# A change to a kernel

A Trainium2 kernel in Tile. Each change is traced through the code before it is run; then its result is given, and at the end why.

## The inputs

From the reference program:

~~~python
kernel_name = 'mk_conv_preact_d2_conv_nchw32_5b27bc'
~~~

The reference program's inputs, by name, type and shape:

~~~text
x: float32 [8, 32, 128, 128]
L0_conv_dct_w: float32 [256, 8, 1, 1]
L0_conv_w1: float32 [256, 256, 1, 1]
L0_conv_w2: float32 [256, 1, 3, 3]
L0_conv_w3: float32 [256, 256, 1, 1]
L0_conv_w4: float32 [256, 1, 3, 3]
L0_conv_w5: float32 [256, 256, 1, 1]
L0_conv_w6: float32 [256, 1, 3, 3]
L0_conv_inv_dct_w: float32 [256, 8, 1, 1]
L0_conv_agg_w: float32 [32, 256, 1, 1]
L1_conv_kernel: float32 [5, 5]
~~~

## The kernel

This version passes the check below. Parts that the changes do not touch are left out, as marked.

~~~python
from collections import deque
from contextlib import ExitStack
import concourse.bass as bass
import concourse.tile as tile
from concourse import mybir
from concourse._compat import with_exitstack
F32 = mybir.dt.float32
BF16 = mybir.dt.bfloat16
U32 = mybir.dt.uint32
AF = mybir.ActivationFunctionType
ALU = mybir.AluOpType
ORDERED = {mybir.EngineType.PE, mybir.EngineType.DVE, mybir.EngineType.Activation}
P = 128
C, K, H, W = 32, 8, 128, 128
CK = C * K
NO = 25
R = 8
NS = H // R
TW = 12
NT = 11
QW = TW + 4
HR = 38
HX = W + 4
SR = 6
EPS = 1e-5
C_ID = 2
C_B = 132
C_G = C_B + 152
C_G2 = C_G + 128
C_M32 = C_G2 + 32
C_M16 = C_M32 + 32
C_Q = C_M16 + 16
C_BASE = C_Q + 1
C_N = C_BASE + 4
# ... lines 35 to 51 left out
):
    nc = tc.nc
    NB = x.shape[0]
    const = ctx.enter_context(tc.tile_pool(name="const", bufs=1))
    keep = ctx.enter_context(tc.tile_pool(name="keep", bufs=1))
    xnp = ctx.enter_context(tc.tile_pool(name="xn", bufs=1))
    work = ctx.enter_context(tc.tile_pool(name="work", bufs=2))
    dram = ctx.enter_context(
        tc.tile_pool(name="dram", bufs=2, space=bass.MemoryType.DRAM)
    )
    ps_x = ctx.enter_context(
        tc.tile_pool(name="ps_x", bufs=5, space=bass.MemoryType.PSUM)
    )
    ps_d = ctx.enter_context(
        tc.tile_pool(name="ps_d", bufs=1, space=bass.MemoryType.PSUM)
    )
    def load_image(b, *engines):
        xn = xnp.tile([P, HR, HX], F32, name=f"xn_{b}", tag="xn")
        for rg in range(4):
            engine = engines[rg % len(engines)]
            s = slice(C * rg, C * (rg + 1))
            lo = 32 * rg - 3
            a, z = max(lo, 0), min(lo + HR, H)
            engine.dma_start(xn[s, a - lo : z - lo, 2 : 2 + W], x[b, :, a:z, :])
            for r in range(HR):
                y = lo + r
                if y < 0 or y >= H:
                    y = min(max(y, 0), H - 1)
                    engine.dma_start(
                        xn[s, r : r + 1, 2 : 2 + W], x[b, :, y : y + 1, :]
                    )
        return xn
    first = load_image(0, nc.scalar, nc.sync)
    cst = const.tile([P, C_N], F32, name="cst")
    nc.sync.dma_start(cst, consts)
    ident = cst[:, C_ID : C_ID + P]
    lw1 = const.tile([P, 2, CK], F32, name="lw1")
    lw3 = const.tile([P, 2, CK], F32, name="lw3")
    lw5 = const.tile([P, 2, CK], F32, name="lw5")
    ldct = const.tile([P, 2, 64], F32, name="ldct")
    lagg = const.tile([P, 2, C], F32, name="lagg")
    dwd = const.tile([P, 3, 2, 4, 3, C], F32, name="dwd")
    tb = [const.tile([P, 4, 4, W], F32, name=f"t{i}") for i in range(3)]
    tv = [const.tile([P, R + 2, W + 2], F32, name=f"tv{i}") for i in range(3)]
    for t in tv:
        nc.gpsimd.memset(t, 0.0)
    dwv = const.tile([P, 3, 9], F32, name="dwv")
    for n, w in enumerate((w2, w4, w6)):
        nc.sync.dma_start(dwv[:, n], w[P:CK].rearrange("p o a b -> p (o a b)"))
    band = const.tile([P, 5, P], F32, name="band")
    kb = const.tile([P, 25], F32, name="kb")
    ones = const.tile([C, P], F32, name="ones")
    nc.gpsimd.memset(ones, 1.0)
    neg = const.tile([P, 60], F32, name="neg")
    nc.vector.memset(neg, 0.0)
    nc.vector.tensor_copy(neg[:, 28:32], cst[:, C_B + 24 : C_B + 24 + P : 32])
    nplace = const.tile([P, 1], F32, name="nplace")
    nc.vector.tensor_scalar(nplace, cst[:, C_Q : C_Q + 1], -1.0, None, op0=ALU.mult)
    inner = const.tile([P, 2], F32, name="inner")
    for i in range(2):
        nc.vector.tensor_reduce(
            inner[:, i : i + 1],
            cst[:, C_M32 + 3 * i : C_M32 + C : 4],
            axis=mybir.AxisListType.X,
            op=ALU.add,
        )
    nc.vector.tensor_scalar(inner, inner, -1.0, 1.0, op0=ALU.mult, op1=ALU.add)
    with tc.tile_pool(name="setup", bufs=1) as sp:
        dwt = sp.tile([P, 3, 4, 9], F32, name="dwt")
        for n, w in enumerate((w2, w4, w6)):
# ... lines 122 to 127 left out
            for u in range(2):
                for dy in range(3):
                    s = slice(C * (u + dy), C * (u + dy + 1))
                    nc.gpsimd.tensor_tensor(
                        dwd[s, n, u],
                        cst[s, C_M32 : C_M32 + C]
                        .unsqueeze(1)
                        .unsqueeze(1)
                        .to_broadcast([C, 4, 3, C]),
                        dwt[s, n, :, 3 * dy : 3 * dy + 3].unsqueeze(3).to_broadcast([C, 4, 3, C]),
                        ALU.mult,
                    )
    xbp = ctx.enter_context(tc.tile_pool(name="xb", bufs=2))
    accp = ctx.enter_context(tc.tile_pool(name="acc", bufs=1))
    ps_dw = ctx.enter_context(
        tc.tile_pool(name="ps_dw", bufs=1, space=bass.MemoryType.PSUM)
    )
    dsum = keep.tile([P, R + 2, W + 2], F32, name="dsum")
    nc.gpsimd.memset(dsum, 0.0)
    held = set()
    xtd, xbd, idxd, x1d, stats = {}, {}, {}, {}, {}
    queues = {"D": deque(), "A": deque(), "P": deque(), "Q": deque()}
    PAIR = 1.95
    pairs = [0]
    now = [0]
    def push(task):
        want = next(task, None)
        if want:
            which, cost, *wait = want
            queues[which].append((cost, task, now[0] + (wait[0] if wait else 0)))
    def run(which, credit=1e9):
        q, took = queues[which], 0.0
        for _ in range(len(q) if which != "D" else 1000):
            i = next(
                (
                    i
                    for i, (c, _, at) in enumerate(q)
                    if at <= now[0] and (c != PAIR or pairs[0] < 2)
                ),
                None,
            )
            if i is None or took >= credit:
                break
            cost, task, _ = q[i]
            del q[i]
            took += cost
            pairs[0] += cost == PAIR
            push(task)
        if which == "Q":
            pairs[0] = 0
        return took
    def inverse_std(dst, var, tmp):
        nc.vector.tensor_scalar(tmp, var, EPS, None, op0=ALU.add)
        yield "A", 0
        nc.scalar.activation(tmp, tmp, AF.Sqrt)
        yield "D", 0.1
        nc.vector.reciprocal(dst, tmp)
    def group_stats(mv, name):
        lhsT = cst[:, C_G : C_G + P]
        mr = work.tile([P, 2], F32, name=f"mr_{name}", tag="mr")
        tmp = work.tile([P, 2], F32, name=f"tmp_{name}", tag="stmp")
        yield "P", 0
        pm = ps_x.tile([P, 512], F32, name=f"pm_{name}", tag="x")
        nc.tensor.matmul(pm[:, 0:1], lhsT, mv[:, 0:1], start=True, stop=True)
        nc.scalar.copy(mr[:, 0:1], pm[:, 0:1])
        yield "D", 0.3
        nc.vector.tensor_sub(tmp[:, 0:1], mv[:, 0:1], mr[:, 0:1])
# ... lines 195 to 198 left out
        pv = ps_x.tile([P, 512], F32, name=f"pv_{name}", tag="x")
# ... lines 200 to 204 left out
    def weights():
        natural, kc = {}, None
        for i, (name, w) in enumerate((("w1", w1), ("w3", w3), ("w5", w5))):
            t = accp.tile([P, 2, R * W // 2], F32, name=f"nat_{name}", tag=f"acc{i + 1}0")
# ... lines 209 to 212 left out
        kc = accp.tile([P, 2, R * W // 2], F32, name="w1_kc", tag="acc31")
# ... lines 214 to 219 left out
        for name, dst in (("w1", lw1), ("w3", lw3), ("w5", lw5)):
            for g in range(2):
                yield "P", 0
                ps = ps_x.tile([P, 512], F32, name=f"ps_{name}_{g}", tag="x")
# ... lines 224 to 230 left out
    def mixes():
        dq = work.tile([P, 2, K], F32, name="dq", tag="dq", bufs=1)
# ... lines 233 to 238 left out
        m8 = work.tile([P, 8], F32, name="m8", tag="m16", bufs=1)
        yield "D", 1.0, 10
        nc.vector.tensor_reduce(
            m8,
            cst[:, C_M32 : C_M32 + C].rearrange("p (a c) -> p c a", c=8),
            axis=mybir.AxisListType.X,
            op=ALU.add,
        )
        for m in range(2):
            nc.vector.tensor_tensor(
                ldct[:, m].rearrange("p (c i) -> p c i", i=K),
                m8.unsqueeze(2).to_broadcast([P, 8, K]),
                dq[:, m].unsqueeze(1).to_broadcast([P, 8, K]),
                ALU.mult,
            )
        iv = work.tile([P, 2, K], F32, name="iv", tag="iv", bufs=1)
        nc.sync.dma_start(iv, inv_w.rearrange("(m p) k a b -> p m (k a b)", p=P))
        ag = work.tile([C, CK], F32, name="ag", tag="xr")
        nc.sync.dma_start(ag, agg_w.rearrange("c i a b -> c (i a b)"))
        for m in range(2):
            yield "D", 0.5
            ib = work.tile([P, P], F32, name=f"ib_{m}", tag="xm")
            nc.vector.tensor_tensor(
                ib.rearrange("p (c k) -> p c k", k=K),
                cst[:, C_M16 : C_M16 + 16].unsqueeze(2).to_broadcast([P, 16, K]),
                iv[:, m].unsqueeze(1).to_broadcast([P, 16, K]),
                ALU.mult,
            )
            yield "P", 0
            ps = ps_x.tile([P, 512], F32, name=f"ps_ag_{m}", tag="x")[:, :C]
            nc.tensor.transpose(ps, ag[:, m * P : (m + 1) * P], ident[:C, :C])
            agt = work.tile([P, C], F32, name=f"agt_{m}", tag="agt")
            nc.scalar.copy(agt, ps)
            yield "P", 0
            ps2 = ps_x.tile([P, 512], F32, name=f"ps_ia_{m}", tag="x")[:, :C]
            nc.tensor.matmul(ps2, ib, agt, start=True, stop=True)
            nc.scalar.copy(lagg[:, m], ps2)
    def bands():
        nc.sync.dma_start(kb, k5.rearrange("a b -> (a b)").partition_broadcast(P))
        for dx in range(5):
            yield "D", 1.8
            nc.vector.tensor_scalar(
                band[:, dx], cst[:, 0:P], kb[:, dx : dx + 1], None, op0=ALU.mult
            )
            for i in range(1, 5):
                nc.vector.scalar_tensor_tensor(
                    band[:, dx],
                    cst[:, i : i + P],
                    kb[:, 5 * i + dx : 5 * i + dx + 1],
                    band[:, dx],
                    op0=ALU.mult,
                    op1=ALU.add,
                )
    def prep(b):
        xn = load_image(b, nc.gpsimd) if b else first
        yield "P", 0
        yield "D", 5.5
        st = work.tile([P, 8, 6], F32, name=f"st_{b}", tag="st")
        for i in range(8):
            nc.vector.bn_stats(
                st[:, i], xn[:, 3 + 4 * i : 7 + 4 * i, 2 : 2 + W]
            )
        mv = work.tile([P, 2], F32, name=f"mv_{b}", tag="mv")
        nc.vector.bn_aggr(mv, st.rearrange("p a b -> p (a b)"))
        yield "A", 0
        nc.scalar.copy(xn[:, :, 0:2], xn[:, :, 2:3].to_broadcast([P, HR, 2]))
        nc.scalar.copy(
            xn[:, :, 2 + W :], xn[:, :, 1 + W : 2 + W].to_broadcast([P, HR, 2])
        )
        mr = yield from group_stats(mv, f"a{b}")
        nc.vector.tensor_scalar(
            xn, xn, mr[:, 0:1], mr[:, 1:2], op0=ALU.subtract, op1=ALU.mult
        )
        push(sources(b, xn))
        idx = work.tile([P, 4, 8, K, 4], U32, name=f"idx_{b}", tag="idx", bufs=1)
        sq = dram.tile([NO // 2, 4, HR - 2, HX], F32, name=f"sq_{b}", tag="sq")
        for i in range((HR - 2) // SR):
            pd = ps_d.tile([P, SR // 2, HX], F32, name=f"pd_{b}_{i}", tag="pd")
            for aa in ((2, 4), (0, 0), (1, 1), (3, 2), (4, 3), (5, 5)):
                yield "D", PAIR
                push(squares(b, i, pd, xn, aa, sq, idx))
    def sources(b, xn):
        xl = dram.tile([H, W, C], F32, name=f"xl_{b}", tag="xl")
        for r in range(0, 32, 4):
            yield "P", 0
            pt = ps_x.tile([P, 4, P], F32, name=f"px_{b}_{r}", tag="x")
            for q in range(4):
                nc.tensor.transpose(pt[:, q], xn[:, 3 + r + q, 2 : 2 + W], ident)
            xs = work.tile([P, 4, P], F32, name=f"xs_{b}_{r}", tag="ct")
            nc.scalar.copy(xs, pt)
            for q in range(4):
                nc.gpsimd.dma_start(
                    xl.rearrange("(g r) x c -> r x g c", g=4)[r + q],
                    xs[:, q].rearrange("p (g c) -> p g c", c=C),
                )
        xt = xtd[b] = dram.tile([H, QW, NT, C], F32, name=f"xtd_{b}", tag="xtd")
        for j in range(QW):
            ta, tz = (1 if j < 2 else 0), (NT if j < 10 else NT - 1)
            xa = TW * ta + j - 2
            nc.gpsimd.dma_start(
                xt[:, j, ta:tz], xl[:, xa : xa + TW * (tz - ta - 1) + 1 : TW]
            )
        for ja, jz, t, at in ((0, 2, 0, 0), (10, QW, NT - 1, W - 1)):
            nc.gpsimd.dma_start(
                xt[:, ja:jz, t], xl[:, at : at + 1].to_broadcast([H, jz - ja, C])
            )
    def squares(b, i, pd, xn, aa, sq, idx):
        r0 = SR * i
        ds = []
        for e in range(2):
            o = 13 + 2 * aa[e] + e
            dy, dx = o // 5 - 2, o % 5 - 2
            ca, cz = max(0, -dx), min(HX, HX - dx)
            df = work.tile([P, SR, HX], F32, name=f"df_{b}_{i}_{o}", tag="df", bufs=4)
            nc.vector.tensor_sub(
                df[:, :, ca:cz],
                xn[:, r0 : r0 + SR, ca:cz],
                xn[:, r0 + dy : r0 + dy + SR, ca + dx : cz + dx],
            )
            ds.append((df, ca, cz))
        yield "A", 0
        for df, ca, cz in ds:
            nc.scalar.activation(df[:, :, ca:cz], df[:, :, ca:cz], AF.Square)
        yield "Q", 0
        for e in range(2):
            for h in range(2):
                df, ca, cz = ds[e]
                j = 2 * e + h
                nc.tensor.matmul(
                    pd[C * j : C * (j + 1), :, ca:cz],
                    neg[:, 28 - 4 * aa[e] : 60 - 4 * aa[e]],
                    df[:, SR // 2 * h : SR // 2 * (h + 1), ca:cz],
                    start=aa[0] == 2,
                    stop=aa[0] == 5,
                    skip_group_check=True,
                )
        if aa[0] < 5:
            return
        sm = work.tile([P, SR // 2, HX], F32, name=f"sm_{b}_{i}", tag="sm", bufs=1)
        nc.scalar.copy(sm, pd)
        for e in range(2):
            for h in range(2):
                j = 2 * e + h
                nc.gpsimd.dma_start(
                    sq[e::2, :, r0 + SR // 2 * h : r0 + SR // 2 * (h + 1)].rearrange(
                        "o g r x -> o g (r x)"
                    ),
                    sm[C * j : C * j + 24].rearrange("p r x -> p (r x)"),
                )
        q = {1: 0, 3: 1, 4: 2, 5: 3}.get(i)
        if q is not None:
            push(costs(b, q, sq, idx))
    def costs(b, i, sq, idx):
        yield "A", 0, 2
        while held:
            yield "A", 0, 1
        held.add(b)
        nc.gpsimd.dma_start(
            dsum[52:100, :, 1 : 1 + W],
# ... lines 398 to 407 left out
        v = work.tile([P, R, W + 2], F32, name=f"v_{b}_{i}", tag="v", bufs=1)
# ... lines 409 to 411 left out
        if i == 0:
            nc.vector.scalar_tensor_tensor(
                v[:, 0], dsum[:, 0], inner[:, 0:1], dsum[:, 1], op0=ALU.mult, op1=ALU.add
            )
        r1 = R - 1 if i == 3 else R
        nc.vector.tensor_add(v[:, :r1], v[:, :r1], dsum[:, 2 : 2 + r1])
        if i == 3:
            nc.vector.scalar_tensor_tensor(
                v[:, r1], dsum[:, R + 1], inner[:, 1:2], v[:, r1], op0=ALU.mult, op1=ALU.add
            )
        nc.vector.tensor_add(cost, v[:, :, 0:W], v[:, :, 1 : 1 + W])
        nc.vector.tensor_add(cost, cost, v[:, :, 2 : 2 + W])
        for h in range(0, R, 4):
            yield "P", 0
            pt = ps_x.tile([P, 4, P], F32, name=f"pt_{b}_{i}_{h}", tag="x")
            for q in range(4):
                nc.tensor.transpose(pt[:, q], cost[:, h + q], ident)
            if h:
                held.clear()
            ct = work.tile([P, 4, P], F32, name=f"ct_{b}_{i}_{h}", tag="ct")
            nc.scalar.copy(ct[:, :, 0 : 4 * NO], pt[:, :, 0 : 4 * NO])
            mx = work.tile([P, 16, K], F32, name=f"mx_{b}_{i}_{h}", tag="mx")
            for q in range(4):
                yield "D", 1.85
                y = 8 * i + h + q
                for rg in range(4):
                    c25 = ct[:, q, rg : rg + 4 * NO - 3 : 4]
                    nc.vector.max(mx[:, 4 * q + rg], c25)
                    nc.vector.max_index(
                        idx[:, rg, y // 4, :, y % 4], mx[:, 4 * q + rg], c25
                    )
        push(places(b, idx, i))
    def places(b, idx, i):
        if i == 0:
            idxd[b] = dram.tile([4, 8, K * 4, W], BF16, name=f"idxd_{b}", tag="idxd")
        yield "D", 2.6
        oc = work.tile([P, R, W + 2], F32, name=f"oc_{b}_{i}", tag="v", bufs=1)
        oc = oc.rearrange("p r w -> p (r w)")
        o, ct = oc[:, 0:256], oc[:, 256:512]
        nc.vector.tensor_copy(
            o.rearrange("p (g z) -> p g z", g=4),
            idx[:, :, 2 * i : 2 * i + 2].rearrange("p g s k y -> p g (s k y)"),
        )
        nc.vector.tensor_scalar(ct, o, 5.0, None, op0=ALU.is_ge)
        for lim in (10.0, 15.0, 20.0):
            nc.vector.scalar_tensor_tensor(ct, o, lim, ct, op0=ALU.is_ge, op1=ALU.add)
        nc.vector.scalar_tensor_tensor(o, ct, float(QW - 5), o, op0=ALU.mult, op1=ALU.add)
        o3 = o.rearrange("p (s y) -> p s y", y=4)
        nc.vector.tensor_tensor(
            o3,
            o3,
            cst[:, C_BASE : C_BASE + 4].unsqueeze(1).to_broadcast([P, 64, 4]),
            ALU.add,
        )
        yield "P", 0
        for h in range(2):
            pt = ps_x.tile([P, 512], F32, name=f"pi_{b}_{i}_{h}", tag="x")
            nc.tensor.transpose(pt[:, :P], o[:, h * P : (h + 1) * P], ident)
            li = work.tile([P, P], BF16, name=f"li_{b}_{i}_{h}", tag="li")
            nc.scalar.copy(li, pt[:, :P])
            nc.gpsimd.dma_start(
                idxd[b][2 * h : 2 * h + 2, 2 * i : 2 * i + 2].rearrange("g s k x -> g (s k) x"),
                li,
            )
        ready.add((b, i))
        if i == 3:
            ready.add(b)
    ready = set()
    xbs, xts, ibs, selss = {}, {}, {}, {}
    def gather_load(b, s4, g):
        if g == 0:
            xt = xts[b, s4] = work.tile([P, NT, C], F32, name=f"xt_{b}_{s4}", tag="xt", bufs=3)
            ys = [min(max(4 * s4 - 2 + r, 0), H - 1) for r in range(8)]
            if ys[7] - ys[0] == 7:
                nc.gpsimd.dma_start(
                    xt.rearrange("p t c -> p (t c)"),
                    xtd[b][ys[0] : ys[0] + 8].rearrange("r x t c -> (r x) (t c)"),
                )
            else:
                for r, y in enumerate(ys):
                    nc.gpsimd.dma_start(
                        xt[QW * r : QW * (r + 1)].rearrange("p t c -> p (t c)"),
                        xtd[b][y].rearrange("x t c -> x (t c)"),
                    )
        for k2 in range(2):
            ib = work.tile(
                [P, 2, 4, W], BF16, name=f"ib_{b}_{s4}_{g}_{k2}", tag="ib", bufs=5
            )
            k0 = 4 * g + 2 * k2
            nc.gpsimd.dma_start(
                ib.rearrange("p k y x -> p (k y x)"),
                idxd[b][s4 // 8, s4 % 8, 4 * k0 : 4 * k0 + 8]
                .rearrange("k x -> (k x)")
                .partition_broadcast(P),
            )
            ibs[b, s4, g, k2] = ib
    def gather_select(b, s4, g, k2=(0, 1)):
        for k2 in k2:
            sel = work.tile(
                [P, 2, 4, W], F32, name=f"sel_{b}_{s4}_{g}_{k2}", tag="sel", bufs=4
            )
            ib = ibs.pop((b, s4, g, k2))
            nc.scalar.activation(ib, ib, AF.Square, bias=nplace)
            nc.scalar.activation(sel, ib, AF.Relu, scale=-1.0, bias=1.0)
            selss[b, s4, g, k2] = sel
    def gather_pixels(b, s4, g):
        n, h = s4 // 2, s4 % 2
        if h == 0 and g == 0:
            xbs[b, n] = xbp.tile([P, 2, R, W], F32, name=f"xb_{b}_{n}", tag="xb")
        xb, xt = xbs[b, n], xts[b, s4]
        sels = [selss.pop((b, s4, g, k2)) for k2 in range(2)]
        pg = ps_x.tile([P, 4, W], F32, name=f"pg_{b}_{s4}_{g}", tag="x")
        for t in range(NT):
            xa, xz = TW * t, min(TW * (t + 1), W)
            for j in range(4):
                nc.tensor.matmul(
                    pg[C * j : C * (j + 1), :, xa:xz],
                    xt[:, t],
                    sels[j // 2][:, j % 2, :, xa:xz],
                    start=True,
                    stop=True,
                )
        nc.scalar.copy(xb[:, g, 4 * h : 4 * h + 4], pg)
        if h == 1 and g == 1:
            nc.gpsimd.dma_start(xbd[b][:, :, R * n : R * (n + 1)], xb)
    def rows_before_t(i, b, n):
        t = tb[i - 1]
        if n < NS:
            nc.sync.dma_start(t[0:64, :, 0], t[64:P, :, 3])
        else:
            nc.gpsimd.memset(t[0:64, :, 0], 0.0)
    def rows_before_v(i, b, n):
        v = tv[i - 1]
        if n < NS:
            nc.sync.dma_start(v[:, 0:2], v[:, R : R + 2])
        else:
            nc.gpsimd.memset(v[:, 0 : i + 1], 0.0)
    def pointwise_v(i, b, n, lhsT, src):
        v = tv[i - 1]
        if n == NS:
            nc.gpsimd.memset(v[:, i + 1 : 6], 0.0)
        r0, r1 = (i - 1 if n == 0 else 0), (R if n < NS else i - 1)
        for h in range(0, r1, 4):
            hr = min(4, r1 - h)
            ps = ps_x.tile([P, 4, W], F32, name=f"pv{i}_{b}_{n}_{h}", tag="x")
            for g in range(2):
                nc.tensor.matmul(
                    ps[:, :hr],
                    lhsT[:, g, P:CK],
# ... lines 561 to 564 left out
            a = max(h, r0)
            nc.scalar.copy(v[:, 2 + a : 2 + h + hr, 1 : 1 + W], ps[:, a - h : hr])
    def pointwise_t(i, b, n, lhsT, src):
        t = tb[i - 1]
        nb = 2 if n < NS else 1
        nr = 4 if n < NS else i - 1
        if n == NS and i == 1:
            nc.gpsimd.memset(t[:, :, 2], 0.0)
        else:
            for q in range(2):
                ps = ps_x.tile([P, 2, 2, W], F32, name=f"p{i}_{b}_{n}_{q}", tag="x")
                for e in range(2):
                    s = slice(C * (2 * q + e), C * (2 * q + e + 1))
                    for g in range(2):
                        rows = src(g)
                        for r in range(nr):
                            nc.tensor.matmul(
                                ps[C * r : C * (r + 1), e, :nb],
                                lhsT[:, g, s],
                                rows[:, r : r + 4 * nb - 3 : 4],
                                start=g == 0,
                                stop=g == 1,
                            )
                nc.scalar.copy(
                    t[: C * nr, 2 * q : 2 * q + 2, 2 : 2 + nb], ps[: C * nr, :, :nb]
                )
            for r in range(i - 1) if n == 0 else range(i - 1, 4) if n == NS else ():
                nc.gpsimd.memset(t[C * r : C * (r + 1), :, 2], 0.0)
        nc.sync.dma_start(t[64:P, :, 0:nb], t[0:64, :, 2 : 2 + nb])
        if nb == 2:
            nc.sync.dma_start(t[0:64, :, 1], t[64:P, :, 2])
    def depthwise_v(i, b, n):
        v = tv[i - 1]
        nr = R if n < NS else i
        out_ = accp.tile([P, R, W], F32, name=f"acc{i}_{b}_{n}_1", tag=f"acc{i}1")
        acc = out_[:, :nr]
        for k, (dy, dx) in enumerate(
            ((1, 1), (0, 0), (0, 1), (0, 2), (1, 0), (1, 2), (2, 0), (2, 1), (2, 2))
        ):
            tap = dwv[:, i - 1, 3 * dy + dx : 3 * dy + dx + 1]
            rows = v[:, dy : dy + nr, dx : dx + W]
            if k == 0:
                nc.scalar.activation(acc, rows, AF.Copy, scale=tap)
                yield out_
            else:
                nc.vector.scalar_tensor_tensor(
                    acc, rows, tap, acc, op0=ALU.mult, op1=ALU.add
                )
        yield
# ... lines 614 to 616 left out
    def depthwise_t(i, b, n):
        t = tb[i - 1].rearrange("p q (h k) w -> p q h k w", k=2)
        nb = 2 if n < NS else 1
        pt = [
            ps_dw.tile([P, 2, 2, W], F32, name=f"pw{i}_{b}_{n}_{u}", tag=f"dw{u}")
# ... lines 622 to 624 left out
        parts = ((1, 2), (0, 1)) if i != 2 and n < NS else ((0, 2),)
# ... lines 626 to 640 left out
        acc = accp.tile([P, R, W], F32, name=f"acc{i}_{b}_{n}_0", tag=f"acc{i}0")
        rows = acc.rearrange("p (k e) w -> p e k w", e=4)
# ... lines 643 to 649 left out
    def final_load(b, n):
# ... lines 651 to 654 left out
        xr = work.tile([P, 2 * W], F32, name=f"xr_{b}_{n}", tag="xr")
        xr = xr[:, : nr * nw].rearrange("p (r w) -> p r w", w=nw)
# ... lines 657 to 662 left out
        xf = xbp.tile([P, 2, R, W], F32, name=f"xf_{b}_{n}", tag="xf", bufs=1)
# ... lines 664 to 672 left out
    def final_dct(b, n, acc, xf, j0, j1):
        for r0 in range(0, R, 4):
            a, z = max(r0, j0), min(r0 + 4, j1)
            if a >= z:
                continue
            pc = [
                ps_x.tile([P, 4, W], F32, name=f"pc_{b}_{n}_{m}_{r0}", tag="x") for m in range(2)
            ]
            for h in range(2):
                for m in range(2):
                    o = 64 * ((h + m + 1) % 2)
                    nc.tensor.matmul(
                        pc[m][o : o + 64, : z - a],
                        ldct[64 * h : 64 * h + 64, m],
                        xf[64 * h : 64 * h + 64, m, a:z],
                        start=True,
                        stop=True,
                    )
            for m in range(2):
                nc.vector.tensor_mul(acc[m][:, a:z], acc[m][:, a:z], pc[m][:, : z - a])
    def final_add(b, n, acc, xr, j0, j1):
        ya = R * n - 3 + j0
        whole = j1 - j0 == R
        nr, nw = (2, W) if whole else (j1 - j0, C)
        pa = ps_x.tile([P, 512], F32, name=f"pa_{b}_{n}", tag="x")
        pa = pa[:, : nr * nw].rearrange("p (r w) -> p r w", w=nw)
        for m in range(2):
            for j in range(4):
                ra = 2 * j if whole else j0
                xa = 0 if whole else C * j
                nc.tensor.matmul(
                    pa[C * j : C * (j + 1)],
                    lagg[:, m],
                    acc[m][:, ra : ra + nr, xa : xa + nw],
                    start=m == 0,
                    stop=m == 1,
                )
        yield
        nc.vector.tensor_add(xr, xr, pa)
        nc.vector.bn_stats(stats[b][:, n], xr)
        for j in range(4):
            ra = ya + 2 * j if whole else ya
            xa = 0 if whole else C * j
            nc.gpsimd.dma_start(
                x1d[b][:, ra : ra + nr, xa : xa + nw], xr[C * j : C * (j + 1)]
            )
    def layer1(b):
        yield "D", 0.2
        mv = work.tile([P, 2], F32, name=f"mv1_{b}", tag="mv1")
        nc.vector.bn_aggr(mv, stats[b].rearrange("p a b -> p (a b)"))
        mr = yield from group_stats(mv, f"b{b}")
        dg = work.tile([C, 2, C], F32, name=f"dg_{b}", tag="dg")
# ... lines 725 to 729 left out
        pb = ps_x.tile([P, 512], F32, name=f"pb_{b}", tag="x")
# ... lines 731 to 733 left out
        bc = work.tile([P, 2, C], F32, name=f"bc_{b}", tag="bc")
        nc.scalar.copy(bc.rearrange("p a b -> p (a b)"), pb[:, : 2 * C])
        last = b == NB - 1
        if last:
            ends = xnp.tile([P, HR, HX], F32, name="ends", tag="xn")
# ... lines 739 to 741 left out
        def load(c):
            if last:
                m = work.tile([P, 2, 4, W], F32, name=f"xo_{c}", tag="sel", bufs=4)
                t = [ends[:, c // 4], ends[:, c // 4 + 1], m[:, 0], m[:, 1]]
            else:
                t = [
                    work.tile([P, 4, W], F32, name=f"{name}_{b}_{c}_{e}", tag=name)
# ... lines 749 to 758 left out
        def normalise(c):
            t = xys[c]
            for e in range(2):
                for i in range(4):
                    nc.vector.tensor_scalar(
                        t[3 - 2 * e][:, i],
                        t[e][:, i],
                        bc[:, 0, c + 4 * e + i : c + 4 * e + i + 1],
                        bc[:, 1, c + 4 * e + i : c + 4 * e + i + 1],
                        op0=ALU.subtract,
                        op1=ALU.mult,
                    )
        for c in range(0, C if last else 8, 8):
            load(c)
        push(middle(b, mr))
        for c in range(0, C, 8):
# ... lines 775 to 778 left out
            ps = [
                ps_x.tile([P, 4, W], F32, name=f"p5_{b}_{c}_{e}", tag="x") for e in range(2)
            ]
            t = xys.pop(c)
            for k, dx in enumerate((0, -2, -1, 1, 2)):
                xa, xz = max(0, -dx), min(W, W - dx)
                for h in range(2):
                    for e in range(2):
                        r, o = 64 * h, 64 * ((h + e) % 2)
                        nc.tensor.matmul(
                            ps[e][o : o + 64, :, xa:xz],
                            band[r : r + 64, dx + 2, r : r + 64],
                            t[3 - 2 * e][r : r + 64, :, xa + dx : xz + dx],
                            start=k == 0,
                            stop=k == 4,
                        )
            yield "D", 3.6 if last else 1.6
            if last and c + 8 < C:
                normalise(c + 8)
            for e in range(2):
                y = t[2 * e]
                nc.vector.tensor_add(y, y, ps[e])
                for a, z in ((0, 62), (66, P)):
# ... lines 802 to 804 left out
                    )
            if c + 8 < C and not last:
                yield "A", 0, 1
                load(c + 8)
        done.add((b, 0))
    def middle(b, mr):
        df = work.tile([P, SR, HX], F32, name=f"mid_{b}", tag="mid", bufs=1)
# ... lines 812 to 820 left out
        nc.vector.tensor_scalar(
# ... lines 822 to 825 left out
            op0=ALU.subtract,
            op1=ALU.mult,
        )
        for dy in range(5):
            if dy in (2, 4):
                yield "D", 2.0
            for dx in range(5):
                nc.vector.scalar_tensor_tensor(
# ... lines 834 to 836 left out
                    acc,
                    op0=ALU.mult,
                    op1=ALU.add,
                )
        for r in range(4):
            nc.gpsimd.dma_start(out[b, :, 62 + r], acc[C * r : C * (r + 1)])
        done.add((b, 1))
    done = set()
    steps = [(b, n) for b in range(NB) for n in range(NS + 1)]
    units = [
        (b, 2 * n + h, g) if n < NS else None
        for b, n in steps
        for h in range(2)
        for g in range(2)
    ]
    lws, funcs = (lw1, lw3, lw5), (AF.Relu, AF.Relu, AF.Sigmoid)
    accs, fins = {}, {}
    def unit(stage, u, *rest):
        if 0 <= u < len(units) and units[u]:
            if stage is gather_load:
                at = (units[u][0], units[u][1] % 8 // 2)
                until(lambda: at in ready, 4.0)
            stage(*units[u], *rest)
    def source(i, b, n):
        src = xbs.pop((b, n), None) if i == 1 else accs.pop((i - 1, b, n))
        return (lambda g: src[:, g]) if i == 1 else (lambda g: src[g])
    def end(b, n, xr, j0, j1):
        yield from final_add(b, n, accs.pop((3, b, n)), xr, j0, j1)
        if n == NS:
            push(layer1(b))
    total = 5.5 + 3.3 + 36 * 1.95 + 4 * 4.6 + 32 * 1.85 + 4 * 2.6 + 4 * 3.6 + 6.6
    owed = [0.0]
    def tick(b, i):
        now[0] += 1
        owed[0] += total / (NS - 2 if b else NS - 6) * (0.4 if i == 0 else 0.2)
        owed[0] -= run("D", owed[0]) if owed[0] > 0 else 0
        owed[0] = min(owed[0], 6.0)
    def turn(credit):
        now[0] += 1
        run("D", credit)
        run("A")
        run("P")
        run("Q")
    def until(cond, credit):
        while not cond():
            turn(credit)
    with tc.manual_schedule(engines=ORDERED):
# ... lines 884 to 886 left out
        xbd[0] = dram.tile([P, 2, H, W], F32, name="xbd_0", tag="xbd")
        for i in range(3):
            nc.gpsimd.memset(tb[i][0:64, :, 0], 0.0)
        for u in range(7):
            unit(gather_load, u)
            for _ in range({2: 3, 3: 1}.get(u, 0)):
                turn(4.0)
            unit(gather_select, u - 2)
            unit(gather_pixels, u - 3)
        u = 4
        dt = dv = kept = iter(())
        later = iter(())
        for s in range(len(steps) + 2):
            if s < len(steps):
                b, n = steps[s]
                if s == 2:
                    push(bands())
                if n == (0 if b else 4) and b + 1 < NB:
                    until(lambda: b in ready, 4.0)
                    push(prep(b + 1))
                if n == NS - 1 and b + 1 < NB:
                    until(lambda: b + 1 in ready, 4.0)
                    xbd[b + 1] = dram.tile([P, 2, H, W], F32, name=f"xbd_{b+1}", tag="xbd")
            for i in (3, 2, 1, 0):
# ... lines 911 to 913 left out
                if live:
                    bi, ni = steps[si]
                if live and i:
                    src = source(i, bi, ni)
                    pointwise_v(i, bi, ni, lws[i - 1], src)
                    new_v, new_t = depthwise_v(i, bi, ni), depthwise_t(i, bi, ni)
                    accs[i, bi, ni] = [None, next(new_v)]
                next(later, None)
                if live and not i:
                    if ni == 0:
                        x1d[bi] = dram.tile([C, H, W], F32, name=f"x1d_{bi}", tag="x1d")
                        stats[bi] = work.tile([P, NS + 1, 6], F32, name=f"stat_{bi}", tag="stat")
                    xr, xf, j0, j1 = fins.pop(si)
                run("P")
                if live and not i:
                    final_dct(bi, ni, accs[3, bi, ni], xf, j0, j1)
                run("Q")
                if s < len(steps):
                    unit(gather_select, u + 1, (0,))
                    unit(gather_load, u + 3)
                    tick(b, i)
                next(later, None)
                next(new_v, None)
                if live and i:
                    pointwise_t(i, bi, ni, lws[i - 1], src)
                next(kept, None)
                if s < len(steps):
                    unit(gather_pixels, u)
                next(dt, None)
                run("A")
                next(dv, None)
                if s < len(steps):
                    unit(gather_select, u + 1, (1,))
                    u += 1
                next(dt, None)
                kept, dv, dt = dv, new_v, new_t
                if live and not i:
                    later = end(bi, ni, xr, j0, j1)
                if not i and 0 <= s - 1 < len(steps):
                    fins[s - 1] = final_load(*steps[s - 1])
        next(kept, None)
        for _ in later:
            pass
        until(lambda: {(NB - 1, 0), (NB - 1, 1)} <= done, 4.0)
_INS = [
    "x",
# ... lines 960 to 970 left out
def _constants():
# ... lines 972 to 976 left out
    pair = (p % 32) // 2
    c[:, C_G : C_G + P] = (pair[:, None] == pair[None, :]) / 8.0
    c[:C, C_G2 : C_G2 + C] = (pair[:C, None] == pair[None, :C]) / 2.0
    c[p, C_M32 + p % 32] = 1.0
    c[p, C_M16 + p // 8] = 1.0
    c[:, C_Q] = p
    c[:, C_BASE : C_BASE + 4] = (p % TW)[:, None] + QW * np.arange(4)[None, :]
    return c
def kernel(**inputs):
# ... lines 986 to 994 left out
    for name, a in given.items():
        a = _np.ascontiguousarray(a)
        arrays[f"in_{name}_dram"] = a
        args.append(
            nc.dram_tensor(
# ... lines 1000 to 1003 left out
    args.append(
        nc.dram_tensor("out_0_dram", shape, _mybir.dt.float32, kind="ExternalOutput").ap()
# ... lines 1006 to 1011 left out
~~~

## The check

Each version is built for the chip and then run in the instruction-level simulator with its race detector on. The run must end, and the outputs must be finite and agree with the reference within bounds. A version can fail by a data race, a semaphore race, a deadlock, NaN or inf, wrong values, a read of memory that it has not written, or a refusal by the build. The simulator fills memory that was never written with NaN and refuses most reads of bytes that still belong to an earlier tile. Tile gives a tile its slot at its first write; tiles of one tag take their slots in the order in which the code first writes them, while other ready work may be reordered; a deadlock over slots is found when the kernel is built.

## Change 1, to the kernel above

~~~diff
--- before.py
+++ after.py
@@ -16,13 +16,15 @@
 NO = 25
 R = 8
 NS = H // R
-TW = 12
-NT = 11
+TW = 11
+NT = 12
+HW = W // 2
 QW = TW + 4
 HR = 38
 HX = W + 4
 SR = 6
 EPS = 1e-5
+NP = 3
 C_ID = 2
 C_B = 132
 C_G = C_B + 152
@@ -105,8 +107,22 @@
     neg = const.tile([P, 60], F32, name="neg")
     nc.vector.memset(neg, 0.0)
     nc.vector.tensor_copy(neg[:, 28:32], cst[:, C_B + 24 : C_B + 24 + P : 32])
-    nplace = const.tile([P, 1], F32, name="nplace")
-    nc.vector.tensor_scalar(nplace, cst[:, C_Q : C_Q + 1], -1.0, None, op0=ALU.mult)
+    place = cst[:, C_Q : C_Q + 1]
+    ident_b = const.tile([P, P], BF16, name="ident_b")
+    nc.vector.tensor_copy(ident_b, ident)
+    half = const.tile([P, 1], F32, name="half")
+    base = const.tile([P, 4], F32, name="base")
+    nc.vector.tensor_scalar(half, place, float(HW), None, op0=ALU.is_ge)
+    nc.vector.scalar_tensor_tensor(
+        base,
+        half.to_broadcast([P, 4]),
+        -float(HW % TW),
+        cst[:, C_BASE : C_BASE + 4],
+        op0=ALU.mult,
+        op1=ALU.add,
+    )
+    nc.vector.tensor_scalar(half, base[:, 0:1], 0.0, float(TW), op0=ALU.is_lt, op1=ALU.mult)
+    nc.vector.tensor_scalar(base, base, half, None, op0=ALU.add)
     inner = const.tile([P, 2], F32, name="inner")
     for i in range(2):
         nc.vector.tensor_reduce(
@@ -318,30 +334,52 @@
                 yield "D", PAIR
                 push(squares(b, i, pd, xn, aa, sq, idx))
     def sources(b, xn):
-        xl = dram.tile([H, W, C], F32, name=f"xl_{b}", tag="xl")
+        xl = dram.tile([H, W, NP * C], BF16, name=f"xl_{b}", tag="xl")
         for r in range(0, 32, 4):
-            yield "P", 0
-            pt = ps_x.tile([P, 4, P], F32, name=f"px_{b}_{r}", tag="x")
-            for q in range(4):
-                nc.tensor.transpose(pt[:, q], xn[:, 3 + r + q, 2 : 2 + W], ident)
-            xs = work.tile([P, 4, P], F32, name=f"xs_{b}_{r}", tag="ct")
-            nc.scalar.copy(xs, pt)
-            for q in range(4):
+            rows = xn[:, 3 + r : 7 + r, 2 : 2 + W]
+            yield "A", 0
+            parts = [
+                work.tile([P, 4, W], BF16, name=f"part{s}_{b}_{r}", tag=f"part{s}", bufs=1)
+                for s in range(NP)
+            ]
+            rest = work.tile([P, 4, W], F32, name=f"rest_{b}_{r}", tag="rest", bufs=1)
+            nc.scalar.copy(parts[0], rows)
+            yield "D", 0.7
+            nc.vector.tensor_sub(rest, rows, parts[0])
+            yield "A", 0
+            nc.scalar.copy(parts[1], rest)
+            yield "D", 0.7
+            nc.vector.tensor_sub(parts[2], rest, parts[1])
+            for q0 in (0, 2):
+                yield "P", 0
+                pt = ps_x.tile([P, 2, 4, NP, C], BF16, name=f"px_{b}_{r}_{q0}", tag="x")
+                for q in range(2):
+                    for s in range(NP):
+                        nc.tensor.transpose(pt[:, q, :, s], parts[s][:, q0 + q], ident_b)
+                xs = work.tile([P, 2, 4, NP * C], BF16, name=f"xs_{b}_{r}_{q0}", tag="xs")
+                nc.scalar.copy(xs, pt.rearrange("p q g s c -> p q g (s c)"))
+                for q in range(2):
+                    nc.gpsimd.dma_start(
+                        xl.rearrange("(g r) x e -> r x g e", g=4)[r + q0 + q], xs[:, q]
+                    )
+        xt = xtd[b] = dram.tile([H, QW, NT, NP * C], BF16, name=f"xtd_{b}", tag="xtd")
+        for j in range(QW):
+            for f in range(2):
+                ta, tz = f * (NT // 2), (f + 1) * (NT // 2)
+                if j < 2 and f == 0:
+                    ta += 1
+                if HW * f + TW * (NT // 2 - 1) + j - 2 >= W:
+                    tz -= 1
+                xa = HW * f + TW * (ta - f * (NT // 2)) + j - 2
                 nc.gpsimd.dma_start(
-                    xl.rearrange("(g r) x c -> r x g c", g=4)[r + q],
-                    xs[:, q].rearrange("p (g c) -> p g c", c=C),
-                )
-        xt = xtd[b] = dram.tile([H, QW, NT, C], F32, name=f"xtd_{b}", tag="xtd")
-        for j in range(QW):
-            ta, tz = (1 if j < 2 else 0), (NT if j < 10 else NT - 1)
-            xa = TW * ta + j - 2
+                    xt[:, j, ta:tz], xl[:, xa : xa + TW * (tz - ta - 1) + 1 : TW]
+                )
+        jz = W + 2 - HW - TW * (NT // 2 - 1)
+        for ja, jz, t, at in ((0, 2, 0, 0), (jz, QW, NT - 1, W - 1)):
             nc.gpsimd.dma_start(
-                xt[:, j, ta:tz], xl[:, xa : xa + TW * (tz - ta - 1) + 1 : TW]
-            )
-        for ja, jz, t, at in ((0, 2, 0, 0), (10, QW, NT - 1, W - 1)):
-            nc.gpsimd.dma_start(
-                xt[:, ja:jz, t], xl[:, at : at + 1].to_broadcast([H, jz - ja, C])
-            )
+                xt[:, ja:jz, t], xl[:, at : at + 1].to_broadcast([H, jz - ja, NP * C])
+            )
+        sourced.add(b)
     def squares(b, i, pd, xn, aa, sq, idx):
         r0 = SR * i
         ds = []
@@ -443,7 +481,7 @@
         push(places(b, idx, i))
     def places(b, idx, i):
         if i == 0:
-            idxd[b] = dram.tile([4, 8, K * 4, W], BF16, name=f"idxd_{b}", tag="idxd")
+            idxd[b] = dram.tile([4, 8, 2, K * 4, HW], BF16, name=f"idxd_{b}", tag="idxd")
         yield "D", 2.6
         oc = work.tile([P, R, W + 2], F32, name=f"oc_{b}_{i}", tag="v", bufs=1)
         oc = oc.rearrange("p r w -> p (r w)")
@@ -460,7 +498,7 @@
         nc.vector.tensor_tensor(
             o3,
             o3,
-            cst[:, C_BASE : C_BASE + 4].unsqueeze(1).to_broadcast([P, 64, 4]),
+            base.unsqueeze(1).to_broadcast([P, 64, 4]),
             ALU.add,
         )
         yield "P", 0
@@ -469,22 +507,25 @@
             nc.tensor.transpose(pt[:, :P], o[:, h * P : (h + 1) * P], ident)
             li = work.tile([P, P], BF16, name=f"li_{b}_{i}_{h}", tag="li")
             nc.scalar.copy(li, pt[:, :P])
-            nc.gpsimd.dma_start(
-                idxd[b][2 * h : 2 * h + 2, 2 * i : 2 * i + 2].rearrange("g s k x -> g (s k) x"),
-                li,
-            )
+            for f in range(2):
+                nc.gpsimd.dma_start(
+                    idxd[b][i, 4 * h : 4 * h + 4, f],
+                    li[:, HW * f : HW * (f + 1)],
+                )
         ready.add((b, i))
         if i == 3:
             ready.add(b)
-    ready = set()
-    xbs, xts, ibs, selss = {}, {}, {}, {}
-    def gather_load(b, s4, g):
-        if g == 0:
-            xt = xts[b, s4] = work.tile([P, NT, C], F32, name=f"xt_{b}_{s4}", tag="xt", bufs=3)
+    ready, sourced = set(), set()
+    xbs, xts, ibs = {}, {}, {}
+    def gather_load(b, s4, f):
+        if f == 0:
+            xt = xts[b, s4] = work.tile(
+                [P, NT, NP * C], BF16, name=f"xt_{b}_{s4}", tag="xt", bufs=3
+            )
             ys = [min(max(4 * s4 - 2 + r, 0), H - 1) for r in range(8)]
             if ys[7] - ys[0] == 7:
                 nc.gpsimd.dma_start(
-                    xt.rearrange("p t c -> p (t c)"),
+                    xt[: 8 * QW].rearrange("p t c -> p (t c)"),
                     xtd[b][ys[0] : ys[0] + 8].rearrange("r x t c -> (r x) (t c)"),
                 )
             else:
@@ -493,46 +534,36 @@
                         xt[QW * r : QW * (r + 1)].rearrange("p t c -> p (t c)"),
                         xtd[b][y].rearrange("x t c -> x (t c)"),
                     )
-        for k2 in range(2):
-            ib = work.tile(
-                [P, 2, 4, W], BF16, name=f"ib_{b}_{s4}_{g}_{k2}", tag="ib", bufs=5
-            )
-            k0 = 4 * g + 2 * k2
-            nc.gpsimd.dma_start(
-                ib.rearrange("p k y x -> p (k y x)"),
-                idxd[b][s4 // 8, s4 % 8, 4 * k0 : 4 * k0 + 8]
-                .rearrange("k x -> (k x)")
-                .partition_broadcast(P),
-            )
-            ibs[b, s4, g, k2] = ib
-    def gather_select(b, s4, g, k2=(0, 1)):
-        for k2 in k2:
-            sel = work.tile(
-                [P, 2, 4, W], F32, name=f"sel_{b}_{s4}_{g}_{k2}", tag="sel", bufs=4
-            )
-            ib = ibs.pop((b, s4, g, k2))
-            nc.scalar.activation(ib, ib, AF.Square, bias=nplace)
-            nc.scalar.activation(sel, ib, AF.Relu, scale=-1.0, bias=1.0)
-            selss[b, s4, g, k2] = sel
-    def gather_pixels(b, s4, g):
+        ib = work.tile([P, K, 4, HW], BF16, name=f"ib_{b}_{s4}_{f}", tag="sel", bufs=4)
+        nc.gpsimd.dma_start(
+            ib.rearrange("p k y x -> p (k y x)"),
+            idxd[b][s4 % 8 // 2, s4 // 8 * 2 + s4 % 2, f].rearrange("k x -> (k x)").partition_broadcast(P),
+        )
+        ibs[b, s4, f] = ib
+    def gather_select(b, s4, f):
+        ib = ibs[b, s4, f]
+        nc.vector.tensor_scalar(ib, ib, place, None, op0=ALU.is_equal)
+    def gather_pixels(b, s4, f):
         n, h = s4 // 2, s4 % 2
-        if h == 0 and g == 0:
+        if h == 0 and f == 0:
             xbs[b, n] = xbp.tile([P, 2, R, W], F32, name=f"xb_{b}_{n}", tag="xb")
         xb, xt = xbs[b, n], xts[b, s4]
-        sels = [selss.pop((b, s4, g, k2)) for k2 in range(2)]
-        pg = ps_x.tile([P, 4, W], F32, name=f"pg_{b}_{s4}_{g}", tag="x")
-        for t in range(NT):
-            xa, xz = TW * t, min(TW * (t + 1), W)
-            for j in range(4):
-                nc.tensor.matmul(
-                    pg[C * j : C * (j + 1), :, xa:xz],
-                    xt[:, t],
-                    sels[j // 2][:, j % 2, :, xa:xz],
-                    start=True,
-                    stop=True,
-                )
-        nc.scalar.copy(xb[:, g, 4 * h : 4 * h + 4], pg)
-        if h == 1 and g == 1:
+        sel = ibs.pop((b, s4, f))
+        pg = ps_x.tile([P, 2, 4, HW], F32, name=f"pg_{b}_{s4}_{f}", tag="x")
+        for t in range(NT // 2):
+            xa, xz = TW * t, min(TW * (t + 1), HW)
+            for s in range(NP):
+                for j in range(4):
+                    nc.tensor.matmul(
+                        pg[C * j : C * (j + 1), :, :, xa:xz],
+                        xt[: 8 * QW, f * (NT // 2) + t, C * s : C * (s + 1)],
+                        sel[: 8 * QW, j : j + 5 : 4, :, xa:xz],
+                        start=s == 0,
+                        stop=s == NP - 1,
+                        skip_group_check=True,
+                    )
+        nc.scalar.copy(xb[:, :, 4 * h : 4 * h + 4, HW * f : HW * (f + 1)], pg)
+        if h == 1 and f == 1:
             nc.gpsimd.dma_start(xbd[b][:, :, R * n : R * (n + 1)], xb)
     def rows_before_t(i, b, n):
         t = tb[i - 1]
@@ -844,10 +875,10 @@
     done = set()
     steps = [(b, n) for b in range(NB) for n in range(NS + 1)]
     units = [
-        (b, 2 * n + h, g) if n < NS else None
+        (b, 2 * n + h, f) if n < NS else None
         for b, n in steps
         for h in range(2)
-        for g in range(2)
+        for f in range(2)
     ]
     lws, funcs = (lw1, lw3, lw5), (AF.Relu, AF.Relu, AF.Sigmoid)
     accs, fins = {}, {}
@@ -855,7 +886,7 @@
         if 0 <= u < len(units) and units[u]:
             if stage is gather_load:
                 at = (units[u][0], units[u][1] % 8 // 2)
-                until(lambda: at in ready, 4.0)
+                until(lambda: at in ready and at[0] in sourced, 4.0)
             stage(*units[u], *rest)
     def source(i, b, n):
         src = xbs.pop((b, n), None) if i == 1 else accs.pop((i - 1, b, n))
@@ -864,7 +895,7 @@
         yield from final_add(b, n, accs.pop((3, b, n)), xr, j0, j1)
         if n == NS:
             push(layer1(b))
-    total = 5.5 + 3.3 + 36 * 1.95 + 4 * 4.6 + 32 * 1.85 + 4 * 2.6 + 4 * 3.6 + 6.6
+    total = 5.5 + 3.3 + 8 * 1.4 + 36 * 1.95 + 4 * 4.6 + 32 * 1.85 + 4 * 2.6 + 4 * 3.6 + 6.6
     owed = [0.0]
     def tick(b, i):
         now[0] += 1
@@ -929,7 +960,7 @@
                     final_dct(bi, ni, accs[3, bi, ni], xf, j0, j1)
                 run("Q")
                 if s < len(steps):
-                    unit(gather_select, u + 1, (0,))
+                    unit(gather_select, u + 1)
                     unit(gather_load, u + 3)
                     tick(b, i)
                 next(later, None)
@@ -943,7 +974,6 @@
                 run("A")
                 next(dv, None)
                 if s < len(steps):
-                    unit(gather_select, u + 1, (1,))
                     u += 1
                 next(dt, None)
                 kept, dv, dt = dv, new_v, new_t
~~~

### Trace

1. Hunks in order.
- Constants: `TW = 11`, `NT = 12`, `HW = 64`, `NP = 3`, so `QW = 15`; `_constants` uses `TW` and `QW` for `C_BASE`.
- Setup: `nplace` is removed; `place`, `ident_b` (bf16), `half` and `base` are added.
- `sources`: a three-way bf16 split with tags `part0..2`, `rest`, `xs`; bf16 PE transposes into `pt` of shape `[P, 2, 4, NP, C]`, tag `x`; `xl` and `xtd` become bf16 with rows of 96; `sourced` is added.
- `places`: `idxd` becomes `[4, 8, 2, 32, 64]`; `base` replaces the `C_BASE` slice; each `li` is stored by two DMAs.
- `gather_load`: `xt` is bf16 `[P, 12, 96]` on 120 partitions; one `ib` of shape `[P, K, 4, HW]` under tag `sel`.
- `gather_select`: one in-place VectorE `is_equal`.
- `gather_pixels`: `pg` is `[P, 2, 4, HW]`, with groups of three matmuls.
- Driver: `g` becomes `f`, the `sourced` wait, `total`, one select call per unit.

2. `base`. It must be `(p % 64) % 11 + 15*y`. For p = 70: `p % 11 = 4`, `half = 1`, 4 − 9 = −5, negative, +11 gives 6, and (70−64) % 11 = 6. For p = 127: 127 % 11 = 6, −3, +11 gives 8, and 63 % 11 = 8. For p = 10: `half = 0`, 10 stays. The correction is taken from column 0 and added to all four columns, which keep their 15*y. The largest index is 10 + 4 + 15*(3+4) = 119, below `8 * QW = 120` and exact in bf16.

3. The split. `parts[0]` is bf16 of `rows`, `rest` the fp32 remainder, `parts[1]` bf16 of `rest`, `parts[2]` the bf16 of what remains. The three sum to near fp32 precision. All are written before the transposes. The `bufs=1` tags are reused at the next `r`, after both of its `P` steps, when all readers have been traced. All operands are SBUF and start at partition 0.

4. The bf16 transpose. `pt` holds 2*4*3*32*2 = 1536 bytes, within one 2 KiB bank. The output `pt[:, q, :, s]` is four runs of 32 elements at a step of 96. Is a non-contiguous 2-byte output misplaced? The Trainium skill, page "PSUM — Partial Sum Buffer", states that a transpose writes its input dtype uncast, and writes 2-byte slots in pairs. Each element lands at its own address when the step is unit and every innermost run is even and starts on a 4-byte boundary. Runs start at q*768 + g*192 + s*64 bytes with length 32, so the condition holds. Six transposes per tile cover q 0..1 and s 0..2, so `nc.scalar.copy(xs, ...)` reads only written bytes. Input partition (g c) becomes column (g, c), row 32g + r + q0 + q, matching `"(g r) x e -> r x g e"`.

5. `xtd` fill. Tile t of half f starts at x = 64f + 11t', and column j holds x + j − 2.
- j = 0, f = 0: ta = 1, tz = 6, xa = 9, slice 9:54:11 gives 5 columns.
- j = 14, f = 0: ta = 0, xa = 12, last column 67, 6 columns.
- f = 1: the test 64 + 55 + j − 2 ≥ 128 holds for j ≥ 11, so tz = 11; j = 14 gives xa = 76, last 120. For j = 10 the last column is 127.
- The edge `jz = 130 − 64 − 55 = 11` fills j 11..14 of t = 11; the tuple list is evaluated before `jz` is rebound.
Every (j, t) is written, and all DMAs are bf16 to bf16.

6. `idxd` layout. `o` is (g, s, k, y) = 4*2*8*4 = 256; half h carries g = 2h..2h+1, so `li` partitions are (g', s, k, y). The write to `idxd[b][i, 4h:4h+4, f]` has shape [4, 32, 64] with second index 2g + s. The read is `[s4 % 8 // 2, s4 // 8 * 2 + s4 % 2, f]`. For s4 = 13: g = 1, strip 5, i = 2, s = 1, so [2, 3], which is what the read computes. For s4 = 31 the result is [3, 7]. The gate `at in ready` names the same i.

7. `xt`. Partitions 0..119 are written on both paths (8 × 15) and only `xt[: 8 * QW]` is read. `ib` is written on all 128 partitions, 2048 elements from `(k x)`. The select uses an fp32 pointer scalar on bf16 data, which is a legal form.

8. PSUM groups in `pg`, 2*4*64*4 = 2048 bytes, one bank. For each t and j the order on quadrant j is s = 0 (start), s = 1, s = 2. Do interleaved groups clear each other's bits? The same skill page states that a first matmul clears bits only in the bank × quadrants it writes; the four j use different quadrants, with M = 32. On one quadrant, group t finishes s = 2 before group t+1 starts, and PE matmuls complete in program order. The start at t+1 clears bits, not data. Columns run 0:11, ..., 44:55, then 55:64, so the whole tile is written. `sel[:120, j:j+5:4]` picks k = j and j+4, which is the old k = 4g + j with g as the second dim of `xb`. Moving size 2*4*11 = 88, three free dims on both sides.

9. Slots of tag `sel`, 4 bufs, 4096 bytes each. Prologue: trip u loads u and runs pixels u−3, so loads 0..3 fill four slots, pixels 0 frees one before load 4. After the prologue, loads 4..6 are live. Main loop, u = 4: select 5, load 7 (live 4..7), pixels 4. Select 4 was done by prologue trip 6, and each unit is selected exactly once, which an in-place compare needs. Load u+3 takes the slot of u−1, whose matmuls were traced the trip before. In `layer1` the last image takes four `xo` tiles under `sel`, after n == NS, when all gathers have been traced. No cycle over slots shows.

10. SBUF. Removed: tag `ib`, 5 × 2048 = 10240; `xt` 3 × 1408 = 4224; `nplace`. Added: `xt` 3 × 2304 = 6912; parts 3 × 1024 = 3072; `rest` 2048; `xs` 2 × 1536 = 3072; `ident_b` 256; `half`, `base` about 64. Net: 15424 − 14464, about +1 KiB. The total cannot be formed, since lines with allocations are left out. The PSUM bank count is unchanged.

11. Trace-time order. `sources` now yields through A, D and P queues; `until(... at[0] in sourced)` runs `turn` until `xtd[b]` has all its writers traced, so no read of `xtd` precedes them. `xn` has one slot and now stays live longer; `prep(b + 1)` is pushed at n == 4 or 0, after gathers of image b were gated on `sourced`. Its new readers are on ScalarE and VectorE, each waiting only on work traced earlier. Parts of `layer1`, `costs` and the schedule opening are left out and are not judged.

12. Weighing. No certain fault was found. The riskiest new access is the strided bf16 transpose `pt[:, q, :, s]`, closed by the even, word-aligned 32-element runs; next is the accumulation in `pg`, closed by `start=s == 0` with s completing inside each t. Residual risks are the 1 KiB SBUF growth and a builder refusal of the strided outputs. The forecast is a pass.

Verdict before the run: it passes the check (chance of passing: 66 in 100).

### Result

The version passed the check. It also gave the right result on a Trainium2 chip.

## Why change 1 passed

A near version deadlocked:

~~~text
DeadlockException: Deadlock detected!
Tile xn_3_26016 (needed by I-26017, InstDMACopy from kernel.py::77) is waiting for a slot of tag 'xn' of pool 'xn' (bufs=1); all of that tag's slots are held by xn_2_13631.
Tile xs_2_20_0_21334 (needed by I-21335, InstTensorCopy from kernel.py::360) is waiting for a slot of tag 'ct' of pool 'work' (bufs=2); all of that tag's slots are held by ct_2_1_4_20355, ct_2_2_0_21124.
Tile pv2_1_9_4_21491 (needed by I-21492, InstMatmult from kernel.py::589) is waiting for a slot of tag 'x' of pool 'ps_x' (bufs=5); all of that tag's slots are held by p3_1_8_0_21373, p3_1_8_1_21391, pg_1_22_0_21413, pv2_1_9_0_21487, px_2_20_0_21327.
[cut]
~~~

From that version to this one:

~~~diff
--- before.py
+++ after.py
@@ -357,5 +357,5 @@
                     for s in range(NP):
                         nc.tensor.transpose(pt[:, q, :, s], parts[s][:, q0 + q], ident_b)
-                xs = work.tile([P, 2, 4, NP * C], BF16, name=f"xs_{b}_{r}_{q0}", tag="ct")
+                xs = work.tile([P, 2, 4, NP * C], BF16, name=f"xs_{b}_{r}_{q0}", tag="xs")
                 nc.scalar.copy(xs, pt.rearrange("p q g s c -> p q g (s c)"))
                 for q in range(2):
~~~

The fragile place was the pool tag of the new staging tile `xs` in `sources`. The kernel before the change gave `xs` the tag `ct`, shared with the `ct` tiles of `costs` in pool `work` (`bufs=2`). The passing version writes `tag="xs"`, two slots of its own.

With `tag="ct"` the near version deadlocked at build. The message shows `xs_2_20_0_21334` waiting for a `ct` slot, both held by `ct_2_1_4_20355` and `ct_2_2_0_21124`, while its source `px_2_20_0_21327` holds one of the five `x` slots that `pv2_1_9_4_21491` waits for.

The rule comes from the message and the code: a slot is taken at the first write and freed after the tile's last reader, and ScalarE, VectorE and PE are `ORDERED`. A `ct` tile of `costs` is read by VectorE over four later `D` steps (`yield "D", 1.85`). If those reads are traced after the copy into `xs`, the copy blocks ScalarE, and VectorE work ahead of the reads likely waits on ScalarE; the message is cut before it names that edge.

In the old kernel, `sources` was eight short `P` steps with one `xs` each, likely finished before `costs` held both slots. The new one makes sixteen tiles and passes through the `A` and `D` queues, so it overlaps `costs`. Under `tag="xs"`, only the DMAs issued right after the copy read each tile.

The trace in hindsight. The transpose, index and accumulation checks in steps 2 to 8 hold on recount. The trace missed the risk that the near version exposes: steps 1 and 10 list `xs` as a new tag and count its 3072 bytes, but step 9 tests slot cycles for `sel` alone, and no step asks why `xs` left `ct`. Step 9's remark on `xo` rests partly on left-out lines of `layer1`. The result settles both open doubts of step 12: the growth of about 1 KiB fits, and the build accepts the strided outputs. The correct result on the chip supports step 4.

To carry over. When a change lengthens a generator stage or gives it more tiles under a manual schedule, check each tag it shares with another stage: count the slots held by tiles whose readers are traced later on an ordered engine, at the point where the new tile is first written.
